# A change to a kernel

A Trainium2 kernel in Tile. Each change is traced through the code before it is run; then its result is given, and at the end why.

## The inputs

The reference program's inputs, by name, type and shape:

~~~text
L0_attn_x: float32 [16, 256, 128]
L0_attn_ln_g: float32 [128]
L0_attn_ln_b: float32 [128]
L0_attn_w_qkv: float32 [1024, 128]
L0_attn_w_out: float32 [128, 512]
L0_ffn_router_w: float32 [128, 8]
L0_ffn_router_b: float32 [8]
L0_ffn_sw1: float32 [128, 256]
L0_ffn_sb1: float32 [256]
L0_ffn_sw2: float32 [256, 128]
L0_ffn_sb2: float32 [128]
L0_ffn_rw1: float32 [8, 128, 256]
L0_ffn_rb1: float32 [8, 256]
L0_ffn_rw2: float32 [8, 256, 128]
L0_ffn_rb2: float32 [8, 128]
L1_attn_ln_w: float32 [128]
L1_attn_ln_b: float32 [128]
L1_attn_uv_w: float32 [640, 128]
L1_attn_uv_b: float32 [640]
L1_attn_gamma: float32 [2, 128]
L1_attn_beta: float32 [2, 128]
L1_attn_w: float32 [127]
L1_attn_o_w: float32 [128, 256]
L1_attn_o_b: float32 [128]
L1_ffn_gate_w: float32 [32, 128]
L1_ffn_gate_bias: float32 [32]
L1_ffn_expert_gate: float32 [32, 64, 128]
L1_ffn_expert_up: float32 [32, 64, 128]
L1_ffn_expert_down: float32 [32, 128, 64]
L1_ffn_shared_gate: float32 [128, 128]
L1_ffn_shared_up: float32 [128, 128]
L1_ffn_shared_down: float32 [128, 128]
~~~

## The kernel

This version passes the check below.

~~~python
import math
from contextlib import ExitStack
import numpy as np
import concourse.bass as bass
import concourse.tile as tile
from concourse import mybir
from concourse.masks import make_identity
from concourse._compat import with_exitstack
F32 = mybir.dt.float32
AF = mybir.ActivationFunctionType
ALU = mybir.AluOpType
AX = mybir.AxisListType
PSUM = bass.MemoryType.PSUM
P = 128
B, N, D = 16, 256, 128
T = B * N
G = 512
NG = T // G
NC = G // P
HEADS, DH = 8, 64
E0, H0 = 8, 256
E1, I1 = 32, 64
NGRP = 4
GE = E1 // NGRP
EPS = 1e-5
NEG = -3.4028234663852886e38
TAKEN = -(2.0 ** 127)
ROUTED = 2.5
VEC = {}
for _n, _k in (("ln_g", 1), ("ln_b", 1), ("sb1", 2), ("sb2", 1), ("rb1", 16), ("ln_w1", 1), ("ln_b1", 1),
               ("ub", 2), ("bb", 1), ("bsb", 1), ("g", 2), ("gs", 2), ("be", 2), ("bes", 2), ("ob", 1)):
    VEC[_n] = (sum(k for _, k in VEC.values()), _k)
NVEC = sum(k for _, k in VEC.values())
@with_exitstack
def two_layers(ctx: ExitStack, tc: tile.TileContext, a: dict, out: bass.AP):
    nc = tc.nc
    x_d = a["x"]
    const = ctx.enter_context(tc.tile_pool(name="const", bufs=1))
    keep = ctx.enter_context(tc.tile_pool(name="keep", bufs=NG + 1))
    small = ctx.enter_context(tc.tile_pool(name="small", bufs=4))
    ps = ctx.enter_context(tc.tile_pool(name="ps", bufs=6, space=PSUM))
    pacc = ctx.enter_context(tc.tile_pool(name="pacc", bufs=2, space=PSUM))
    def mm_tile(name):
        return ps.tile([P, G], F32, tag="mm", name=name)
    def acc_tile(name):
        return pacc.tile([P, G], F32, tag="acc", name=name)
    def load(name, shape, src=None, eng=None, pool=const):
        t = pool.tile(shape, F32, tag=name, name=name)
        (eng or nc.scalar).dma_start(out=t, in_=a[name] if src is None else src)
        return t
    xs = []
    for g in range(NG):
        xg = const.tile([P, NC, D], F32, tag=f"x{g}", name=f"x{g}")
        xs.append(xg)
    x_r = x_d.rearrange("(g c p) d -> g p c d", p=P, c=NC)
    nc.sync.dma_start(out=xs[0], in_=x_r[0])
    vec = load("vec", [P, NVEC])
    first = ExitStack()
    w_a = first.enter_context(tc.tile_pool(name="w_a", bufs=1))
    wv = load("wv", [P, 512], pool=w_a)
    wqk = load("wqk", [P, 512], pool=w_a)
    wqks = load("wqks", [P, 512], pool=w_a)
    cosq = load("cosq", [P, N], pool=w_a, eng=nc.sync)
    sinq = load("sinq", [P, N], pool=w_a, eng=nc.sync)
    cosk = load("cosk", [P, N], pool=w_a, eng=nc.sync)
    sink = load("sink", [P, N], pool=w_a, eng=nc.sync)
    mask = load("mask", [P, 2, N], pool=w_a, eng=nc.sync)
    wo = load("wo", [P, 4, D], pool=w_a)
    rtw = load("rtw", [P, E0])
    rtb = load("rtb", [P, NC, E0], src=a["rtb"].partition_broadcast(P))
    tie0 = load("tie0", [P, E0 * E0], src=a["tie0"].partition_broadcast(P))
    for g in range(1, NG):
        nc.sync.dma_start(out=xs[g], in_=x_r[g])
    sw1 = load("sw1", [P, H0])
    sw2 = load("sw2", [P, 2, D])
    rw1 = load("rw1", [P, E0, H0])
    rw2 = load("rw2", [P, 2 * E0, D])
    rb2 = load("rb2", [E0, D])
    sel0 = load("sel0", [E0, E0, P])
    gtw = load("gtw", [P, E1])
    gtb = load("gtb", [P, NC, E1], src=a["gtb"].partition_broadcast(P))
    tieg = load("tieg", [P, NGRP * NGRP], src=a["tieg"].partition_broadcast(P))
    def col(name, i=0):
        at = VEC[name][0] + i
        return vec[:, at : at + 1]
    ident = const.tile([P, P], F32, tag="ident", name="ident")
    make_identity(nc, ident)
    mhalf = const.tile([P, NC], F32, tag="mhalf", name="mhalf")
    nc.gpsimd.memset(mhalf, -0.5)
    w0_all = const.tile([P, NG, NC, E0], F32, tag="w0_all", name="w0_all")
    sc_all = const.tile([P, NG, NC, E1], F32, tag="sc_all", name="sc_all")
    def normalise(dst, src, name):
        st = small.tile([P, NC, 6], F32, tag="bst", name=f"bst_{name}")
        mv = small.tile([P, NC, 2], F32, tag="bmv", name=f"bmv_{name}")
        for c in range(NC):
            nc.vector.bn_stats(out=st[:, c, :], in_=src[:, c, :])
        for c in range(NC):
            nc.vector.bn_aggr(out=mv[:, c, :], in_=st[:, c, :])
        ve = small.tile([P, NC], F32, tag="bve", name=f"bve_{name}")
        nc.vector.tensor_scalar(ve, mv[:, :, 1], EPS, None, ALU.add)
        rs = small.tile([P, NC], F32, tag="brs", name=f"brs_{name}")
        nc.gpsimd.tensor_tensor(rs, ve, mhalf, ALU.pow)
        for c in range(NC):
            nc.vector.tensor_scalar(
                dst[:, c, :], src[:, c, :], mv[:, c, 0:1], rs[:, c : c + 1], ALU.subtract, ALU.mult
            )
    def transposed(src, name):
        t = mm_tile(name)
        for c in range(NC):
            nc.tensor.transpose(t[:, c * P : (c + 1) * P], src[:, c, :], ident)
        return t
    def weights_transposed(w, n, pool, name):
        t = mm_tile(f"{name}_ps")
        for c in range(NC):
            nc.tensor.transpose(t[:n, c * P : (c + 1) * P], w[:, c, :], ident)
        s = pool.tile([n, G], F32, tag=name, name=name)
        nc.vector.tensor_copy(s, t[:n, :])
        return s
    def before(rank, v, tie, n, name):
        v_o = v.unsqueeze(2).to_broadcast([P, NC, n, n])
        v_i = v.unsqueeze(3).to_broadcast([P, NC, n, n])
        gt = small.tile([P, NC, n, n], F32, tag=f"gt{n}", name=f"gt_{name}")
        eq = small.tile([P, NC, n, n], F32, tag=f"eq{n}", name=f"eq_{name}")
        nc.vector.tensor_tensor(gt, v_o, v_i, ALU.is_gt)
        nc.vector.tensor_tensor(eq, v_o, v_i, ALU.is_equal)
        nc.vector.tensor_tensor(
            eq.rearrange("p c i j -> p c (i j)"),
            eq.rearrange("p c i j -> p c (i j)"),
            tie.unsqueeze(1).to_broadcast([P, NC, n * n]),
            ALU.mult,
        )
        nc.vector.tensor_tensor(gt, gt, eq, ALU.add)
        nc.vector.tensor_reduce(rank, gt, AX.X, ALU.add)
    def route0(g, xnT):
        ps_r = mm_tile(f"rt_{g}")
        ps_r = ps_r[:, : NC * E0].rearrange("p (c e) -> p c e", e=E0)
        for c in range(NC):
            nc.tensor.matmul(ps_r[:, c, :], xnT[:, c * P : (c + 1) * P], rtw, start=True, stop=True)
        lg = small.tile([P, NC, E0], F32, tag="lg", name=f"lg_{g}")
        nc.vector.tensor_tensor(lg, ps_r, rtb, ALU.add)
        mx = small.tile([P, NC], F32, tag="rmx", name=f"rmx_{g}")
        nc.vector.tensor_reduce(mx, lg, AX.X, ALU.max)
        nc.vector.tensor_tensor(lg, lg, mx.unsqueeze(2).to_broadcast([P, NC, E0]), ALU.subtract)
        pr = small.tile([P, NC, E0], F32, tag="pr", name=f"pr_{g}")
        nc.scalar.activation(pr, lg, AF.Exp)
        sm = small.tile([P, NC], F32, tag="rsm", name=f"rsm_{g}")
        nc.vector.tensor_reduce(sm, pr, AX.X, ALU.add)
        nc.vector.reciprocal(sm, sm)
        nc.vector.tensor_tensor(pr, pr, sm.unsqueeze(2).to_broadcast([P, NC, E0]), ALU.mult)
        rk = small.tile([P, NC, E0], F32, tag="rk", name=f"rk_{g}")
        before(rk, pr, tie0, E0, f"r0_{g}")
        nc.vector.scalar_tensor_tensor(w0_all[:, g], rk, 2.0, pr, ALU.is_lt, ALU.mult)
    yTs, xnTs = [], []
    with first as pa:
        wk = pa.enter_context(tc.tile_pool(name="wkA", bufs=2))
        def prepare(g):
            xn = wk.tile([P, NC, D], F32, tag="xn", name=f"xn_{g}")
            normalise(xn, xs[g], f"a{g}")
            xh = wk.tile([P, NC, D], F32, tag="xh", name=f"xh_{g}")
            normalise(xh, xn, f"b{g}")
            t = transposed(xn, f"xnT_{g}")
            xnT = keep.tile([P, G], F32, tag="xnT", name=f"xnTs_{g}")
            nc.scalar.copy(xnT, t)
            t = transposed(xh, f"xhT_{g}")
            xhT = wk.tile([P, G], F32, tag="xhT", name=f"xhTs_{g}")
            nc.scalar.activation(xhT, t, AF.Identity, bias=col("ln_b"), scale=col("ln_g"))
            v = wk.tile([P, NC, 512], F32, tag="v", name=f"v_{g}")
            for c in range(NC):
                pv = mm_tile(f"pv_{g}_{c}")
                nc.tensor.matmul(pv, xhT[:, c * P : (c + 1) * P], wv, start=True, stop=True)
                nc.scalar.copy(v[:, c, :], pv)
            route0(g, xnT)
            xnTs.append(xnT)
            return xhT, v
        def over(t):
            return t.unsqueeze(1).to_broadcast([P, 2, N])
        def rotated(g, hp, xhT):
            h = slice(hp * P, (hp + 1) * P)
            pq = mm_tile(f"pq_{g}_{hp}")
            nc.tensor.matmul(pq, wqk[:, h], xhT, start=True, stop=True)
            pw = mm_tile(f"pw_{g}_{hp}")
            nc.tensor.matmul(pw, wqks[:, h], xhT, start=True, stop=True)
            got = []
            for what, cs, sn in (("q", cosq, sinq), ("k", cosk, sink)):
                r = wk.tile([P, 2, N], F32, tag=f"rot{what}", name=f"{what}_{g}_{hp}")
                s = wk.tile([P, 2, N], F32, tag=f"rots{what}", name=f"s{what}_{g}_{hp}")
                nc.vector.tensor_tensor(r, pq.rearrange("p (b n) -> p b n", n=N), over(cs), ALU.mult)
                nc.vector.tensor_tensor(s, pw.rearrange("p (b n) -> p b n", n=N), over(sn), ALU.mult)
                nc.gpsimd.tensor_tensor(r, r, s, ALU.add)
                got.append(r)
            return got
        def scores(q, k, b, name):
            pr = wk.tile([P, 2, 2, N], F32, tag="pr", name=f"p_{name}", bufs=3)
            mx = small.tile([P, 4], F32, tag="amx", name=f"mx_{name}")
            sm = small.tile([P, 4], F32, tag="asm", name=f"sm_{name}")
            for h in range(2):
                rows = slice(h * DH, (h + 1) * DH)
                sp = mm_tile(f"s_{name}_{h}").rearrange("p (i j) -> p i j", j=N)
                for i in range(2):
                    nc.tensor.matmul(
                        sp[:, i, :], q[rows, b, i * P : (i + 1) * P], k[rows, b, :], start=True, stop=True
                    )
                for i in range(2):
                    nc.vector.tensor_tensor_reduce(
                        out=pr[:, h, i, :], in0=sp[:, i, :], in1=mask[:, i, :], scale=1.0, scalar=NEG,
                        op0=ALU.add, op1=ALU.max, accum_out=mx[:, 2 * h + i : 2 * h + i + 1],
                    )
            nm = small.tile([P, 4], F32, tag="anm", name=f"nm_{name}")
            nc.vector.tensor_scalar(nm, mx, -1.0, None, ALU.mult)
            for n in range(4):
                row = pr[:, n // 2, n % 2, :]
                nc.scalar.activation(
                    row, row, AF.Exp, bias=nm[:, n : n + 1], scale=1.0, accum_out=sm[:, n : n + 1]
                )
            nc.vector.reciprocal(sm, sm)
            for n in range(4):
                row = pr[:, n // 2, n % 2, :]
                nc.vector.tensor_scalar(row, row, sm[:, n : n + 1], None, ALU.mult)
            return pr
        def attend(pr, v, oT, hp, b, name):
            pT = wk.tile([P, 2, 2, N], F32, tag="pT", name=f"pT_{name}")
            ot = acc_tile(f"o_{name}")
            for h in range(2):
                tp = mm_tile(f"t_{name}_{h}")
                for j in range(2):
                    for i in range(2):
                        at = j * N + i * P
                        nc.tensor.transpose(tp[:, at : at + P], pr[:, h, i, j * P : (j + 1) * P], ident)
                copy = nc.vector.tensor_copy if h else nc.scalar.copy
                copy(pT[:, h].rearrange("p j i -> p (j i)"), tp)
            for h in range(2):
                for j in range(2):
                    nc.tensor.matmul(
                        ot[h * DH : (h + 1) * DH, :N],
                        v[:, 2 * b + j, (2 * hp + h) * DH : (2 * hp + h + 1) * DH],
                        pT[:, h, j, :],
                        start=(j == 0),
                        stop=(j == 1),
                    )
            nc.scalar.copy(oT[:, hp, b * N : (b + 1) * N], ot[:, :N])
        def project(g, oT):
            yp = acc_tile(f"y0_{g}")
            for hp in range(4):
                nc.tensor.matmul(yp, wo[:, hp, :], oT[:, hp, :], start=(hp == 0), stop=(hp == 3))
            yT = keep.tile([P, G], F32, tag="yT", name=f"yT_{g}")
            nc.scalar.activation(yT, yp, AF.Identity, bias=col("sb2"))
            yTs.append(yT)
        pending = []
        ready = prepare(0)
        for g in range(NG):
            xhT, v = ready
            oT = wk.tile([P, 4, G], F32, tag="oT", name=f"oT_{g}")
            qk = rotated(g, 0, xhT)
            for hp in range(4):
                q, k = qk
                for b in range(2):
                    name = f"{g}_{hp}_{b}"
                    pr = scores(q, k, b, name)
                    if b == 0 and hp < 3:
                        qk = rotated(g, hp + 1, xhT)
                    if hp == 3 and b == 0 and g + 1 < NG:
                        ready = prepare(g + 1)
                    if pending:
                        pending.pop(0)()
                    def rest(pr=pr, v=v, oT=oT, hp=hp, b=b, name=name, g=g):
                        attend(pr, v, oT, hp, b, name)
                        if hp == 3 and b == 1:
                            project(g, oT)
                    pending.append(rest)
        for f in pending:
            f()
    late = ctx.enter_context(tc.tile_pool(name="late", bufs=1))
    uvu = load("uvu", [P, 256], pool=late, eng=nc.sync)
    uvv = load("uvv", [P, 256], pool=late, eng=nc.sync)
    uvb = load("uvb", [P, P], pool=late, eng=nc.sync)
    uvs = load("uvs", [P, P], pool=late, eng=nc.sync)
    vb = load("vb", [P, 256], src=a["vb"].partition_broadcast(P), pool=late, eng=nc.sync)
    cosr = load("cosr", [P, N], pool=late, eng=nc.sync)
    sinr = load("sinr", [P, N], pool=late, eng=nc.sync)
    biasT = load("biasT", [P, 2, N], pool=late, eng=nc.sync)
    ow = load("ow", [P, 2, D], pool=late, eng=nc.sync)
    sel1 = load("sel1", [E1, E1 // 2, P], pool=late, eng=nc.sync)
    eg = load("eg", [P, E1 // 2, P], pool=late, eng=nc.sync)
    eu = load("eu", [P, E1 // 2, P], pool=late, eng=nc.sync)
    ed = load("ed", [P, E1 // 2, D], pool=late, eng=nc.sync)
    sg = load("sg", [P, P], pool=late, eng=nc.sync)
    su = load("su", [P, P], pool=late, eng=nc.sync)
    sd = load("sd", [P, D], pool=late, eng=nc.sync)
    xhTs, xn1Ts = [], []
    with ExitStack() as pb:
        wk = pb.enter_context(tc.tile_pool(name="wkB", bufs=2))
        def finish0(g, yp):
            y = wk.tile([P, G], F32, tag="y", name=f"ys_{g}")
            nc.vector.tensor_tensor(y, yp, yTs[g], ALU.add)
            yr = y.rearrange("p (c t) -> p c t", t=P)
            t = transposed(yr, f"yt_{g}")
            nc.vector.tensor_tensor(xs[g], xs[g], t.rearrange("p (c d) -> p c d", d=D), ALU.add)
            xn = wk.tile([P, NC, D], F32, tag="xn", name=f"xn1_{g}")
            normalise(xn, xs[g], f"c{g}")
            nc.gpsimd.tensor_tensor(xs[g], xs[g], xn, ALU.add)
            xh = wk.tile([P, NC, D], F32, tag="xh", name=f"xh1_{g}")
            normalise(xh, xn, f"d{g}")
            t = transposed(xn, f"xn1T_{g}")
            xnT = keep.tile([P, G], F32, tag="xnT", name=f"xn1Ts_{g}")
            nc.scalar.copy(xnT, t)
            xn1Ts.append(xnT)
            t = transposed(xh, f"xh1T_{g}")
            xhT = keep.tile([P, G], F32, tag="yT", name=f"xh1Ts_{g}")
            nc.scalar.activation(xhT, t, AF.Identity, bias=col("ln_b1"), scale=col("ln_w1"))
            xhTs.append(xhT)
            gl = mm_tile(f"gl_{g}")
            for c in range(NC):
                nc.tensor.matmul(
                    gl[:, c * E1 : (c + 1) * E1], xnT[:, c * P : (c + 1) * P], gtw, start=True, stop=True
                )
            nc.vector.tensor_copy(sc_all[:, g].rearrange("p c e -> p (c e)"), gl[:, : NC * E1])
        last = None
        for g in range(NG):
            xnT = xnTs[g]
            wT = weights_transposed(w0_all[:, g], E0, wk, "wT0")
            yp = acc_tile(f"y1_{g}")
            nc.tensor.matmul(yp, rb2, wT, start=True, stop=False)
            queue = []
            for n in range(-1, E0):
                if n >= 0:
                    bc = mm_tile(f"bc0_{g}_{n}")
                    nc.tensor.matmul(bc, sel0[:, n, :], wT, start=True, stop=True)
                for c in range(2):
                    w1 = (sw1 if n < 0 else rw1[:, n])[:, c * P : (c + 1) * P]
                    b1 = col("sb1", c) if n < 0 else col("rb1", 2 * n + c)
                    w2 = sw2[:, c, :] if n < 0 else rw2[:, 2 * n + c, :]
                    hp = mm_tile(f"h0_{g}_{n}_{c}")
                    nc.tensor.matmul(hp, w1, xnT, start=True, stop=True)
                    h = wk.tile([P, G], F32, tag="h", name=f"h0s_{g}_{n}_{c}", bufs=4)
                    nc.scalar.activation(h, hp, AF.Gelu, bias=b1)
                    if n >= 0:
                        nc.vector.tensor_tensor(h, h, bc, ALU.mult)
                    queue.append((w2, h))
                    if len(queue) > 2:
                        w, r = queue.pop(0)
                        nc.tensor.matmul(yp, w, r, start=False, stop=False)
                if n == 0 and last is not None:
                    finish0(*last)
                    last = None
            for w, r in queue:
                nc.tensor.matmul(yp, w, r, start=False, stop=(r is queue[-1][1]))
            last = (g, yp)
        finish0(*last)
    with ExitStack() as pc:
        wk = pc.enter_context(tc.tile_pool(name="wkC", bufs=2))
        flat = sc_all.rearrange("p g c e -> p (g c e)")
        nc.scalar.activation(flat, flat, AF.Sigmoid)
        def route1(g):
            sc = sc_all[:, g]
            ch = small.tile([P, NC, E1], F32, tag="ch", name=f"ch_{g}")
            nc.vector.tensor_tensor(ch, sc, gtb, ALU.add)
            t8 = small.tile([P, NC * NGRP, 8], F32, tag="t8", name=f"t8_{g}")
            chg = ch.rearrange("p c (q e) -> p (c q) e", e=GE)
            for n in range(NC * NGRP):
                nc.vector.max(out=t8[:, n, :], in_=chg[:, n, :])
            gs = small.tile([P, NC, NGRP], F32, tag="gsum", name=f"gs_{g}")
            nc.vector.tensor_tensor(gs.rearrange("p c q -> p (c q)"), t8[:, :, 0], t8[:, :, 1], ALU.add)
            rk = small.tile([P, NC, NGRP], F32, tag="grk", name=f"grk_{g}")
            before(rk, gs, tieg, NGRP, f"r1_{g}")
            nc.vector.tensor_scalar(rk, rk, 2.0, None, ALU.is_lt)
            nc.vector.tensor_tensor(
                chg, chg, rk.rearrange("p c q -> p (c q)").unsqueeze(2).to_broadcast([P, NC * NGRP, GE]), ALU.mult
            )
            nc.vector.tensor_scalar(ch, ch, 0.0, None, ALU.add)
            m8 = small.tile([P, NC, 8], F32, tag="m8", name=f"m8_{g}")
            rp = small.tile([P, NC, E1], F32, tag="rp", name=f"rp_{g}")
            for c in range(NC):
                nc.vector.max(out=m8[:, c, :], in_=ch[:, c, :])
            for c in range(NC):
                nc.vector.match_replace(
                    out=rp[:, c, :], in_to_replace=m8[:, c, :], in_values=ch[:, c, :], imm_value=TAKEN
                )
            w = small.tile([P, NC, E1], F32, tag="w1", name=f"w1_{g}")
            nc.vector.scalar_tensor_tensor(w, rp, TAKEN, sc, ALU.is_equal, ALU.mult)
            sm = small.tile([P, NC], F32, tag="wsm", name=f"wsm_{g}")
            nc.vector.tensor_reduce(sm, w, AX.X, ALU.add)
            nc.vector.tensor_scalar(sm, sm, 1e-20, None, ALU.add)
            nc.vector.reciprocal(sm, sm)
            nc.vector.tensor_tensor(w, w, sm.unsqueeze(2).to_broadcast([P, NC, E1]), ALU.mult)
            nc.vector.tensor_scalar(w, w, ROUTED, None, ALU.mult)
            return weights_transposed(w, E1, wk, "wT1")
        def gau(g, zp):
            xhT = xhTs[g]
            u = wk.tile([P, 2, G], F32, tag="u", name=f"u_{g}", bufs=1)
            base = []
            for what, w, b in (("b", uvb, col("bb")), ("s", uvs, col("bsb"))):
                pb_ = mm_tile(f"pb{what}_{g}")
                nc.tensor.matmul(pb_, w, xhT, start=True, stop=True)
                t = wk.tile([P, G], F32, tag=f"base{what}", name=f"base{what}_{g}", bufs=1)
                nc.scalar.activation(t, pb_, AF.Silu, bias=b)
                base.append(t)
            v = wk.tile([P, NC, 256], F32, tag="v1", name=f"v1_{g}")
            for c2 in range(NC // 2):
                pv = mm_tile(f"pv1_{g}_{c2}").rearrange("p (c e) -> p c e", e=256)
                for c in range(2):
                    at = (2 * c2 + c) * P
                    nc.tensor.matmul(pv[:, c, :], xhT[:, at : at + P], uvv, start=True, stop=True)
                vv = v[:, 2 * c2 : 2 * c2 + 2, :]
                nc.vector.tensor_tensor(vv, pv, vb.unsqueeze(1).to_broadcast([P, 2, 256]), ALU.add)
                nc.scalar.activation(vv, vv, AF.Silu)
            for e in range(2):
                pu = mm_tile(f"pu_{g}_{e}")
                nc.tensor.matmul(pu, uvu[:, e * P : (e + 1) * P], xhT, start=True, stop=True)
                nc.scalar.activation(u[:, e, :], pu, AF.Silu, bias=col("ub", e))
            qk = []
            for n in range(2):
                r = wk.tile([P, 2, N], F32, tag=f"r1{n}", name=f"r1{n}_{g}")
                s = wk.tile([P, 2, N], F32, tag="r1s", name=f"r1s{n}_{g}")
                rf, sf = (t.rearrange("p b n -> p (b n)") for t in (r, s))
                nc.vector.tensor_scalar(rf, base[0], col("g", n), col("be", n), ALU.mult, ALU.add)
                nc.vector.tensor_scalar(sf, base[1], col("gs", n), col("bes", n), ALU.mult, ALU.add)
                nc.vector.tensor_tensor(r, r, cosr.unsqueeze(1).to_broadcast([P, 2, N]), ALU.mult)
                nc.gpsimd.tensor_tensor(s, s, sinr.unsqueeze(1).to_broadcast([P, 2, N]), ALU.mult)
                nc.gpsimd.tensor_tensor(r, r, s, ALU.add)
                qk.append(r)
            q, k = qk
            gated = wk.tile([P, 2, G], F32, tag="gated", name=f"gated_{g}")
            yield
            kerns = []
            for b in range(2):
                sp = mm_tile(f"s1_{g}_{b}")
                for j in range(2):
                    nc.tensor.matmul(
                        sp[:, j * N : (j + 1) * N], k[:, b, j * P : (j + 1) * P], q[:, b, :], start=True, stop=True
                    )
                kn = wk.tile([P, 2, N], F32, tag="kn", name=f"kn_{g}_{b}")
                kf = kn.rearrange("p j i -> p (j i)")
                nc.vector.scalar_tensor_tensor(
                    kf, sp, 1.0 / math.sqrt(128.0), biasT.rearrange("p j i -> p (j i)"), ALU.mult, ALU.add
                )
                nc.vector.scalar_tensor_tensor(kf, kf, 0.0, kf, ALU.max, ALU.mult)
                kerns.append(kn)
            yield
            for b in range(2):
                op = mm_tile(f"o1_{g}_{b}").rearrange("p (e i) -> p e i", i=N)
                for e in range(2):
                    for j in range(2):
                        nc.tensor.matmul(
                            op[:, e, :], v[:, 2 * b + j, e * P : (e + 1) * P], kerns[b][:, j, :],
                            start=(j == 0), stop=(j == 1),
                        )
                at = slice(b * N, (b + 1) * N)
                nc.vector.tensor_tensor(gated[:, :, at], op, u[:, :, at], ALU.mult)
            yield
            for e in range(2):
                nc.tensor.matmul(zp, ow[:, e, :], gated[:, e, :], start=False, stop=False)
            yield
        def finish1(g, zp):
            z = wk.tile([P, G], F32, tag="z", name=f"z_{g}", bufs=1)
            nc.scalar.activation(z, zp, AF.Identity, bias=col("ob"))
            t = transposed(z.rearrange("p (c t) -> p c t", t=P), f"zt_{g}")
            o = wk.tile([P, NC, D], F32, tag="o", name=f"out_{g}")
            nc.vector.tensor_tensor(o, xs[g], t.rearrange("p (c d) -> p c d", d=D), ALU.add)
            nc.sync.dma_start(out=out.rearrange("(g c p) d -> g p c d", p=P, c=NC)[g], in_=o)
        last = None
        wT = route1(0)
        for g in range(NG):
            xnT = xn1Ts[g]
            zp = acc_tile(f"z_{g}")
            queue = []
            attention = gau(g, zp)
            wT_next = None
            for n in range(-1, E1 // 2):
                wg, wu, wd = (sg, su, sd) if n < 0 else (eg[:, n, :], eu[:, n, :], ed[:, n, :])
                gp = mm_tile(f"g1_{g}_{n}")
                nc.tensor.matmul(gp, wg, xnT, start=True, stop=True)
                up = mm_tile(f"u1_{g}_{n}")
                nc.tensor.matmul(up, wu, xnT, start=True, stop=True)
                h = wk.tile([P, G], F32, tag="h1", name=f"h1_{g}_{n}", bufs=4)
                nc.scalar.activation(h, gp, AF.Silu)
                nc.vector.tensor_tensor(h, h, up, ALU.mult)
                if n >= 0:
                    bc = mm_tile(f"bc1_{g}_{n}")
                    nc.tensor.matmul(bc, sel1[:, n, :], wT, start=True, stop=True)
                    nc.vector.tensor_tensor(h, h, bc, ALU.mult)
                queue.append((wd, h))
                if len(queue) > 2:
                    w, r = queue.pop(0)
                    nc.tensor.matmul(zp, w, r, start=(n == 1), stop=False)
                if n == 0 and last is not None:
                    finish1(*last)
                if n in (2, 5, 8, 11):
                    next(attention)
                if n == 9 and g + 1 < NG:
                    wT_next = route1(g + 1)
            for w, r in queue:
                nc.tensor.matmul(zp, w, r, start=False, stop=(r is queue[-1][1]))
            wT = wT_next
            last = (g, zp)
        finish1(*last)
def _tables():
    f = np.float32
    c = {}
    inv = (f(1.0) / (10000.0 ** (np.arange(0, DH, 2) / DH)).astype(f)).astype(f)
    t = np.arange(3 * P, dtype=f)
    ang = (t[:, None] * inv[None, :]).astype(f).astype(np.float64)
    sbase = (np.arange(0, DH, 2) + 0.4 * DH) / (1.4 * DH)
    scale = sbase[None, :] ** ((t[:, None] - 192.0) / 64.0)
    def rows(m):
        return np.ascontiguousarray(np.tile(m.T, (4, 1)).astype(f))
    sign = np.repeat([-1.0, 1.0, -1.0, 1.0], 32)[:, None].astype(f)
    q, k = slice(P, 3 * P), slice(0, 2 * P)
    c["cosq"] = rows(np.cos(ang[q]) * scale[q] * DH ** -0.5)
    c["sinq"] = rows(np.sin(ang[q]) * scale[q] * DH ** -0.5) * sign
    c["cosk"] = rows(np.cos(ang[k]) / scale[k])
    c["sink"] = rows(np.sin(ang[k]) / scale[k]) * sign
    i, j = np.arange(N)[:, None], np.arange(N)[None, :]
    m = np.where(np.abs(i - j) > P, f(NEG), f(0)).astype(f)
    c["mask"] = m.reshape(2, P, N).transpose(1, 0, 2)
    inv = (10000.0 ** (np.arange(64) / 64)).astype(f)
    ang = (np.arange(N, dtype=f)[:, None] * inv[None, :]).astype(f).astype(np.float64)
    c["cosr"] = np.tile(np.cos(ang).T, (2, 1)).astype(f)
    c["sinr"] = np.concatenate([-np.sin(ang).T, np.sin(ang).T]).astype(f)
    s = np.zeros((E0, E0, P), f)
    s[np.arange(E0), np.arange(E0)] = 1
    c["sel0"] = s
    s = np.zeros((E1, E1 // 2, 2, I1), f)
    for e in range(E1):
        s[e, e // 2, e % 2] = 1
    c["sel1"] = s.reshape(E1, E1 // 2, P)
    for name, n in (("tie0", E0), ("tieg", NGRP)):
        c[name] = np.tril(np.ones((n, n), f), -1).reshape(-1)
    return {n: np.ascontiguousarray(v, dtype=f) for n, v in c.items()}
def _laid_out(v):
    d = {}
    d["x"] = v["L0_attn_x"].reshape(T, D)
    qk, vv = v["L0_attn_w_qkv"][:512], v["L0_attn_w_qkv"][512:]
    d["wqk"] = qk.T
    d["wqks"] = qk.reshape(HEADS, 2, 32, D)[:, ::-1].reshape(512, D).T
    d["wv"] = vv.T
    d["wo"] = v["L0_attn_w_out"].T.reshape(4, P, D).transpose(1, 0, 2)
    d["rtw"] = v["L0_ffn_router_w"]
    d["rtb"] = np.tile(v["L0_ffn_router_b"], (NC, 1))
    d["sw1"] = v["L0_ffn_sw1"]
    d["sw2"] = v["L0_ffn_sw2"].reshape(2, P, D).transpose(1, 0, 2)
    d["rw1"] = v["L0_ffn_rw1"].transpose(1, 0, 2)
    d["rw2"] = v["L0_ffn_rw2"].reshape(2 * E0, P, D).transpose(1, 0, 2)
    d["rb2"] = v["L0_ffn_rb2"]
    uw, ub = v["L1_attn_uv_w"], v["L1_attn_uv_b"]
    def swap(m):
        return np.concatenate([m[64:], m[:64]])
    d["uvu"], d["uvv"] = uw[:256].T, uw[256:512].T
    d["uvb"], d["uvs"] = uw[512:].T, swap(uw[512:]).T
    d["vb"] = ub[256:512]
    w = v["L1_attn_w"]
    diagonals = np.concatenate([np.repeat(w[:1], 65), w, w, np.repeat(w[126:], 192)])
    toeplitz = np.lib.stride_tricks.sliding_window_view(diagonals[::-1], N)[::-1]
    d["biasT"] = toeplitz.reshape(2, P, N).transpose(1, 0, 2)
    d["ow"] = v["L1_attn_o_w"].T.reshape(2, P, D).transpose(1, 0, 2)
    d["gtw"] = v["L1_ffn_gate_w"].T
    d["gtb"] = np.tile(v["L1_ffn_gate_bias"], (NC, 1))
    for n, src in (("eg", "expert_gate"), ("eu", "expert_up")):
        d[n] = v["L1_ffn_" + src].reshape(E1 // 2, P, D).transpose(2, 0, 1)
    d["ed"] = v["L1_ffn_expert_down"].reshape(E1 // 2, 2, D, I1).transpose(1, 3, 0, 2).reshape(P, E1 // 2, D)
    d["sg"], d["su"] = v["L1_ffn_shared_gate"].T, v["L1_ffn_shared_up"].T
    d["sd"] = v["L1_ffn_shared_down"].T
    ga, be = v["L1_attn_gamma"], v["L1_attn_beta"]
    cols = {
        "ln_g": v["L0_attn_ln_g"], "ln_b": v["L0_attn_ln_b"], "sb1": v["L0_ffn_sb1"].reshape(2, P),
        "sb2": v["L0_ffn_sb2"], "rb1": v["L0_ffn_rb1"].reshape(16, P), "ln_w1": v["L1_attn_ln_w"],
        "ln_b1": v["L1_attn_ln_b"], "ub": ub[:256].reshape(2, P), "bb": ub[512:], "bsb": swap(ub[512:]),
        "g": ga, "gs": np.stack([swap(r) for r in ga]), "be": be, "bes": np.stack([swap(r) for r in be]),
        "ob": v["L1_attn_o_b"],
    }
    d["vec"] = np.concatenate([cols[n].reshape(-1, P) for n in VEC]).T
    return {n: np.ascontiguousarray(m) for n, m in d.items()}
def kernel(**inputs):
    import concourse.bacc as _bacc
    from concourse.bass_utils import run_bass_kernel_spmd as _run
    arrays = {**_laid_out({n: np.asarray(m) for n, m in inputs.items()}), **_tables()}
    nc = _bacc.Bacc("TRN2", target_bir_lowering=False, num_devices=1)
    given, args = {}, {}
    for name, m in arrays.items():
        given[f"in_{name}_dram"] = m
        args[name] = nc.dram_tensor(f"in_{name}_dram", m.shape, mybir.dt.from_np(m.dtype), kind="ExternalInput").ap()
    got = nc.dram_tensor("out_0_dram", (T, D), F32, kind="ExternalOutput").ap()
    with tile.TileContext(nc) as tc:
        two_layers(tc, args, got)
    r = _run(nc, [given], core_ids=[0])
    return r.results[0]["out_0_dram"].reshape(B, N, D)
~~~

## The check

Each version is built for the chip and then run in the instruction-level simulator with its race detector on. The run must end, and the outputs must be finite and agree with the reference within bounds. A version can fail by a data race, a semaphore race, a deadlock, NaN or inf, wrong values, a read of memory that it has not written, or a refusal by the build. The simulator fills memory that was never written with NaN and refuses most reads of bytes that still belong to an earlier tile. Tile gives a tile its slot at its first write; tiles of one tag take their slots in the order in which the code first writes them, while other ready work may be reordered; a deadlock over slots is found when the kernel is built.

## Change 1, to the kernel above

~~~diff
--- before.py
+++ after.py
@@ -40,6 +40,7 @@
     small = ctx.enter_context(tc.tile_pool(name="small", bufs=4))
     ps = ctx.enter_context(tc.tile_pool(name="ps", bufs=6, space=PSUM))
     pacc = ctx.enter_context(tc.tile_pool(name="pacc", bufs=2, space=PSUM))
+    rows = ctx.enter_context(tc.tile_pool(name="rows", bufs=2, space=bass.MemoryType.DRAM))
     def mm_tile(name):
         return ps.tile([P, G], F32, tag="mm", name=name)
     def acc_tile(name):
@@ -76,7 +77,6 @@
     rw1 = load("rw1", [P, E0, H0])
     rw2 = load("rw2", [P, 2 * E0, D])
     rb2 = load("rb2", [E0, D])
-    sel0 = load("sel0", [E0, E0, P])
     gtw = load("gtw", [P, E1])
     gtb = load("gtb", [P, NC, E1], src=a["gtb"].partition_broadcast(P))
     tieg = load("tieg", [P, NGRP * NGRP], src=a["tieg"].partition_broadcast(P))
@@ -116,6 +116,10 @@
         s = pool.tile([n, G], F32, tag=name, name=name)
         nc.vector.tensor_copy(s, t[:n, :])
         return s
+    def stored(wT, n, name):
+        d = rows.tile([n, G], F32, tag=f"rows{n}", name=f"rows_{name}")
+        nc.sync.dma_start(out=d, in_=wT)
+        return d
     def before(rank, v, tie, n, name):
         v_o = v.unsqueeze(2).to_broadcast([P, NC, n, n])
         v_i = v.unsqueeze(3).to_broadcast([P, NC, n, n])
@@ -270,22 +274,7 @@
         for f in pending:
             f()
     late = ctx.enter_context(tc.tile_pool(name="late", bufs=1))
-    uvu = load("uvu", [P, 256], pool=late, eng=nc.sync)
-    uvv = load("uvv", [P, 256], pool=late, eng=nc.sync)
-    uvb = load("uvb", [P, P], pool=late, eng=nc.sync)
-    uvs = load("uvs", [P, P], pool=late, eng=nc.sync)
-    vb = load("vb", [P, 256], src=a["vb"].partition_broadcast(P), pool=late, eng=nc.sync)
-    cosr = load("cosr", [P, N], pool=late, eng=nc.sync)
-    sinr = load("sinr", [P, N], pool=late, eng=nc.sync)
-    biasT = load("biasT", [P, 2, N], pool=late, eng=nc.sync)
-    ow = load("ow", [P, 2, D], pool=late, eng=nc.sync)
-    sel1 = load("sel1", [E1, E1 // 2, P], pool=late, eng=nc.sync)
-    eg = load("eg", [P, E1 // 2, P], pool=late, eng=nc.sync)
-    eu = load("eu", [P, E1 // 2, P], pool=late, eng=nc.sync)
-    ed = load("ed", [P, E1 // 2, D], pool=late, eng=nc.sync)
-    sg = load("sg", [P, P], pool=late, eng=nc.sync)
-    su = load("su", [P, P], pool=late, eng=nc.sync)
-    sd = load("sd", [P, D], pool=late, eng=nc.sync)
+    spread = ctx.enter_context(tc.tile_pool(name="spread", bufs=4))
     xhTs, xn1Ts = [], []
     with ExitStack() as pb:
         wk = pb.enter_context(tc.tile_pool(name="wkB", bufs=2))
@@ -314,17 +303,39 @@
                     gl[:, c * E1 : (c + 1) * E1], xnT[:, c * P : (c + 1) * P], gtw, start=True, stop=True
                 )
             nc.vector.tensor_copy(sc_all[:, g].rearrange("p c e -> p (c e)"), gl[:, : NC * E1])
+        def weights0(g):
+            wT = weights_transposed(w0_all[:, g], E0, wk, "wT0")
+            d = stored(wT, E0, f"r0_{g}")
+            pairs = []
+            for q in range(E0 // 2):
+                bc = spread.tile([P, 2, G], F32, tag="bc", name=f"bc0_{g}_{q}")
+                nc.sync.dma_start(out=bc, in_=d[2 * q : 2 * q + 2, :].partition_broadcast(P))
+                pairs.append(bc)
+            return wT, pairs
         last = None
+        weights = weights0(0)
+        uvu = load("uvu", [P, 256], pool=late, eng=nc.sync)
+        uvv = load("uvv", [P, 256], pool=late, eng=nc.sync)
+        uvb = load("uvb", [P, P], pool=late, eng=nc.sync)
+        uvs = load("uvs", [P, P], pool=late, eng=nc.sync)
+        vb = load("vb", [P, 256], src=a["vb"].partition_broadcast(P), pool=late, eng=nc.sync)
+        cosr = load("cosr", [P, N], pool=late, eng=nc.sync)
+        sinr = load("sinr", [P, N], pool=late, eng=nc.sync)
+        biasT = load("biasT", [P, 2, N], pool=late, eng=nc.sync)
+        ow = load("ow", [P, 2, D], pool=late, eng=nc.sync)
+        eg = load("eg", [P, E1 // 2, P], pool=late, eng=nc.sync)
+        eu = load("eu", [P, E1 // 2, P], pool=late, eng=nc.sync)
+        ed = load("ed", [P, E1 // 2, D], pool=late, eng=nc.sync)
+        sg = load("sg", [P, P], pool=late, eng=nc.sync)
+        su = load("su", [P, P], pool=late, eng=nc.sync)
+        sd = load("sd", [P, D], pool=late, eng=nc.sync)
         for g in range(NG):
             xnT = xnTs[g]
-            wT = weights_transposed(w0_all[:, g], E0, wk, "wT0")
+            wT, pairs = weights
             yp = acc_tile(f"y1_{g}")
             nc.tensor.matmul(yp, rb2, wT, start=True, stop=False)
             queue = []
             for n in range(-1, E0):
-                if n >= 0:
-                    bc = mm_tile(f"bc0_{g}_{n}")
-                    nc.tensor.matmul(bc, sel0[:, n, :], wT, start=True, stop=True)
                 for c in range(2):
                     w1 = (sw1 if n < 0 else rw1[:, n])[:, c * P : (c + 1) * P]
                     b1 = col("sb1", c) if n < 0 else col("rb1", 2 * n + c)
@@ -334,6 +345,7 @@
                     h = wk.tile([P, G], F32, tag="h", name=f"h0s_{g}_{n}_{c}", bufs=4)
                     nc.scalar.activation(h, hp, AF.Gelu, bias=b1)
                     if n >= 0:
+                        bc = pairs[n // 2][:, n % 2, :]
                         nc.vector.tensor_tensor(h, h, bc, ALU.mult)
                     queue.append((w2, h))
                     if len(queue) > 2:
@@ -342,6 +354,8 @@
                 if n == 0 and last is not None:
                     finish0(*last)
                     last = None
+                if n == 2 and g + 1 < NG:
+                    weights = weights0(g + 1)
             for w, r in queue:
                 nc.tensor.matmul(yp, w, r, start=False, stop=(r is queue[-1][1]))
             last = (g, yp)
@@ -383,7 +397,18 @@
             nc.vector.reciprocal(sm, sm)
             nc.vector.tensor_tensor(w, w, sm.unsqueeze(2).to_broadcast([P, NC, E1]), ALU.mult)
             nc.vector.tensor_scalar(w, w, ROUTED, None, ALU.mult)
-            return weights_transposed(w, E1, wk, "wT1")
+            d = stored(weights_transposed(w, E1, wk, "wT1"), E1, f"r1_{g}")
+            got = []
+            pairs = d.rearrange("(n two) t -> two n t", two=2)
+            for q in range(E1 // 4):
+                bc = spread.tile([P, 2, G], F32, tag="bc", name=f"bc1_{g}_{q}")
+                for h in range(2):
+                    nc.sync.dma_start(
+                        out=bc[h * I1 : (h + 1) * I1],
+                        in_=pairs[h, 2 * q : 2 * q + 2, :].partition_broadcast(I1),
+                    )
+                got.append(bc)
+            return got
         def gau(g, zp):
             xhT = xhTs[g]
             u = wk.tile([P, 2, G], F32, tag="u", name=f"u_{g}", bufs=1)
@@ -475,9 +500,7 @@
                 nc.scalar.activation(h, gp, AF.Silu)
                 nc.vector.tensor_tensor(h, h, up, ALU.mult)
                 if n >= 0:
-                    bc = mm_tile(f"bc1_{g}_{n}")
-                    nc.tensor.matmul(bc, sel1[:, n, :], wT, start=True, stop=True)
-                    nc.vector.tensor_tensor(h, h, bc, ALU.mult)
+                    nc.vector.tensor_tensor(h, h, wT[n // 2][:, n % 2, :], ALU.mult)
                 queue.append((wd, h))
                 if len(queue) > 2:
                     w, r = queue.pop(0)
@@ -516,13 +539,6 @@
     ang = (np.arange(N, dtype=f)[:, None] * inv[None, :]).astype(f).astype(np.float64)
     c["cosr"] = np.tile(np.cos(ang).T, (2, 1)).astype(f)
     c["sinr"] = np.concatenate([-np.sin(ang).T, np.sin(ang).T]).astype(f)
-    s = np.zeros((E0, E0, P), f)
-    s[np.arange(E0), np.arange(E0)] = 1
-    c["sel0"] = s
-    s = np.zeros((E1, E1 // 2, 2, I1), f)
-    for e in range(E1):
-        s[e, e // 2, e % 2] = 1
-    c["sel1"] = s.reshape(E1, E1 // 2, P)
     for name, n in (("tie0", E0), ("tieg", NGRP)):
         c[name] = np.tril(np.ones((n, n), f), -1).reshape(-1)
     return {n: np.ascontiguousarray(v, dtype=f) for n, v in c.items()}
~~~

### Trace

1. The hunks, in order.
- A DRAM pool `rows`, `bufs=2`, is opened next to the PSUM pools.
- `sel0` (const, 4096 bytes per partition) goes.
- `stored` makes a DRAM tile `[n, G]`, tag `rows8` or `rows32`, and writes it by a sync DMA.
- The `late` loads leave their place; `sel1` (8192 bytes) goes; pool `spread`, `bufs=4`, comes in.
- `weights0` makes `wT0`, a DRAM copy and four `bc` tiles `[P, 2, G]`. The `late` loads now follow `weights0(0)`.
- The per-expert PSUM `bc` and its selector matmul go; `pairs[n // 2][:, n % 2, :]` replaces them. `weights0(g + 1)` is called at `n == 2`.
- `route1` returns eight `bc` tiles, each filled by two DMAs of 64 partitions.
- The second layer multiplies by `wT[n // 2][:, n % 2, :]`.
- The host tables `sel0` and `sel1` go.

2. Names. Does any surviving line read `sel0` or `sel1`? Both matmuls that used them are removed along with the tables. `scores` assigns `rows = slice(...)`, but that name is local to `scores`; `stored` reads the pool from the enclosing function. `pairs`, `d` and `got` are locals of their helpers, or set once per trip by `wT, pairs = weights`. Since `weights` is rebound at `n == 2` while `pairs` is not, experts 3 to 7 still read this group's tiles. Closed.

3. First-layer indices. `d` is `[8, 512]`. `d[2 * q : 2 * q + 2, :].partition_broadcast(P)` has shape `[128, 2, 512]`, the shape of `bc`. For n=0: pair 0, half 0, row 0. For n=5: pair 2, half 1, row 5. For n=7: pair 3, half 1, row 7. The old selector put row n on all partitions, so the values match.

4. Second-layer indices. `d.rearrange("(n two) t -> two n t", two=2)` gives `[2, 16, 512]`, element (h, n) being row 2n+h. For q=3, h=1 the source is rows 13 and 15, broadcast to `[64, 2, 512]` and written to `bc[64:128]`. The old table set `s[e, e // 2, e % 2] = 1`, so for n=6 partitions 64 to 127 carried expert 13. The new read at n=6 is tile 3, half 0, row 13 there and row 12 on partitions 0 to 63. At n=15, tile 7, half 1 holds rows 30 and 31. These agree, and the two DMAs together fill all 128 partitions.

5. Operand legality. The DMAs go SBUF to DRAM and DRAM to SBUF from the sync queue, fp32 on both sides, with neither cast nor accumulate. The zero step is on the source only; the Trainium skill's DMA page allows a repeated source and objects only to a repeated destination. Partition movement on the SBUF side is in dim 0. The multiply takes two SBUF inputs, both starting at partition 0, so the two-quadrant case does not arise.

6. DRAM round trip. Could the broadcast read `d` before its write lands? Sync queue order alone would not protect it: the same page says a later DMA may read stale data and that the wait must be on the first one's completion semaphore. Here `d` is a pool tile, and both write and read are traced accesses of it, including through the rearranged view, so a wait is generated for that dependency. `wT0` and `wT1` have two slots and are held until the stored DMA (and, for `wT0`, the `rb2` matmul) finishes.

7. Slots of `bc` in the first layer. `weights0(0)` fills slots 0 to 3. At g=0, n=2, tiles 4 to 7 are requested. Tile 4 needs slot 0, whose last reader is the multiply of n=1, already written in the code. Tiles 5, 6, 7 wait for n=3, 5, 7. Is anything those multiplies need behind the waiting sync DMAs? They need matmuls, Gelu and PSUM slots; the `late` loads are unrelated to them, and `finish0` issues no DMA. At g=7 nothing is requested. No cycle.

8. Slots of `bc` in the second layer. `route1(0)` asks for eight tiles of a four-slot tag before any has a reader in the code. Does that block for ever? Tiles 0 to 3 take slots freed by the first layer's group 7. Tile 4 waits for the multiply at n=1, tile 7 for n=7. Those readers use tiles 0 to 3 only. While tile 4's DMA waits, tensor, scalar and vector work can continue, because no instruction of trips 0 to 7 consumes tiles 4 to 7. At n=9, `route1(1)` asks for tiles 8 to 15: tile 8 needs tile 4, whose last read is n=9; tile 11 needs tile 7, read at n=15; tile 12 needs tile 8, read at g=1, n=1.

9. The sync queue in that loop. In code order it holds the eight `bc` tiles of g, then `out` of g-1, then `stored` of g+1. Tile 7 of g waits for n=7 of g. Could that multiply wait for the `out` DMA behind it? The add into `o` of g-1 at n=0 needs the slot of g-3, whose DMA stands ahead of tile 7. `z` is released by the transposes. `stored` of g+1 comes after n=9 of g and is needed only by g+1. Even with a strictly in-order queue the chain moves forward, so the eight-on-four suspicion closes.

10. Removed matmuls. The selector matmuls were complete `start=True, stop=True` groups in their own `mm` tiles; their removal lowers the demand for PSUM and leaves `yp` and `zp` flags unchanged: `rb2` still starts `yp`, and `n == 1` still starts `zp`.

11. Space. Widest point is the third phase, in bytes per partition. const without `sel0`: 42240. keep: 9×2×2048 = 36864. small: 4×5504 = 22016. late without `sel1`: 35328. spread: 4×4096 = 16384. wkC: `wT1` 4096, `u` 4096, bases 4096, `v1` 8192, `r10`/`r11` 8192, `r1s` 4096, `gated` 8192, `kn` 4096, `z` 2048, `o` 4096, `h1` 8192, in all 59392. The sum is 212224.

12. Step 11 left out padding. At 32 bytes, `vec` and `mhalf` gain 16 each, and eight 16-byte tags in small gain 16×4 each, 512. That gives 212768. The Trainium skill's SBUF page gives 224 KiB less 16 KiB, about 208 KiB, or 212992. It fits by 224 bytes; the builder's own small constants are not printed. The first phase is near 197400 and shrinks.

13. Moved loads. `late` tiles are first written before their readers in the third phase, and their pool stays open until the end. Opening `spread` and `wkB` before those writes is like `const`, which receives tiles after later pools open; the bytes belong to `late`.

14. Weighing. No ordering, index or slot fault was found. The narrowest point is the space total, a refusal only if unprinted constants exceed 224 bytes. The riskiest new access is the broadcast read of `d` after `nc.sync.dma_start(out=d, in_=wT)`, closed because `d = rows.tile(...)` is a traced tile. The forecast is a pass.

Verdict before the run: it passes the check (chance of passing: 77 in 100).

### Result

The version passed the check. It also gave the right result on a Trainium2 chip.

## Why change 1 passed

A near version was refused by the build:

~~~text
ValueError: Not enough space for pool "wkC" with 58 kb per partition, max_allocated=0 in MemoryType.SB. There was 34.0625 kb per partition left
  Pool allocated at kernel.py:365
  line 600, in kernel: two_layers(tc, args, got)
~~~

From that version to this one (the hunks that bear on the fault; 2 others are left out):

~~~diff
--- before.py
+++ after.py
@@ -275,20 +275,5 @@
             f()
     late = ctx.enter_context(tc.tile_pool(name="late", bufs=1))
-    spread = ctx.enter_context(tc.tile_pool(name="spread", bufs=5))
-    uvu = load("uvu", [P, 256], pool=late, eng=nc.sync)
-    uvv = load("uvv", [P, 256], pool=late, eng=nc.sync)
-    uvb = load("uvb", [P, P], pool=late, eng=nc.sync)
-    uvs = load("uvs", [P, P], pool=late, eng=nc.sync)
-    vb = load("vb", [P, 256], src=a["vb"].partition_broadcast(P), pool=late, eng=nc.sync)
-    cosr = load("cosr", [P, N], pool=late, eng=nc.sync)
-    sinr = load("sinr", [P, N], pool=late, eng=nc.sync)
-    biasT = load("biasT", [P, 2, N], pool=late, eng=nc.sync)
-    ow = load("ow", [P, 2, D], pool=late, eng=nc.sync)
-    eg = load("eg", [P, E1 // 2, P], pool=late, eng=nc.sync)
-    eu = load("eu", [P, E1 // 2, P], pool=late, eng=nc.sync)
-    ed = load("ed", [P, E1 // 2, D], pool=late, eng=nc.sync)
-    sg = load("sg", [P, P], pool=late, eng=nc.sync)
-    su = load("su", [P, P], pool=late, eng=nc.sync)
-    sd = load("sd", [P, D], pool=late, eng=nc.sync)
+    spread = ctx.enter_context(tc.tile_pool(name="spread", bufs=4))
     xhTs, xn1Ts = [], []
     with ExitStack() as pb:
@@ -322,16 +307,30 @@
             wT = weights_transposed(w0_all[:, g], E0, wk, "wT0")
             d = stored(wT, E0, f"r0_{g}")
-            halves = []
-            for q in range(2):
-                bc = spread.tile([P, E0 // 2, G], F32, tag="bc", name=f"bc0_{g}_{q}")
-                e = slice(q * E0 // 2, (q + 1) * E0 // 2)
-                nc.sync.dma_start(out=bc, in_=d[e, :].partition_broadcast(P))
-                halves.append(bc)
-            return wT, halves
+            pairs = []
+            for q in range(E0 // 2):
+                bc = spread.tile([P, 2, G], F32, tag="bc", name=f"bc0_{g}_{q}")
+                nc.sync.dma_start(out=bc, in_=d[2 * q : 2 * q + 2, :].partition_broadcast(P))
+                pairs.append(bc)
+            return wT, pairs
         last = None
         weights = weights0(0)
+        uvu = load("uvu", [P, 256], pool=late, eng=nc.sync)
+        uvv = load("uvv", [P, 256], pool=late, eng=nc.sync)
+        uvb = load("uvb", [P, P], pool=late, eng=nc.sync)
+        uvs = load("uvs", [P, P], pool=late, eng=nc.sync)
+        vb = load("vb", [P, 256], src=a["vb"].partition_broadcast(P), pool=late, eng=nc.sync)
+        cosr = load("cosr", [P, N], pool=late, eng=nc.sync)
+        sinr = load("sinr", [P, N], pool=late, eng=nc.sync)
+        biasT = load("biasT", [P, 2, N], pool=late, eng=nc.sync)
+        ow = load("ow", [P, 2, D], pool=late, eng=nc.sync)
+        eg = load("eg", [P, E1 // 2, P], pool=late, eng=nc.sync)
+        eu = load("eu", [P, E1 // 2, P], pool=late, eng=nc.sync)
+        ed = load("ed", [P, E1 // 2, D], pool=late, eng=nc.sync)
+        sg = load("sg", [P, P], pool=late, eng=nc.sync)
+        su = load("su", [P, P], pool=late, eng=nc.sync)
+        sd = load("sd", [P, D], pool=late, eng=nc.sync)
         for g in range(NG):
             xnT = xnTs[g]
-            wT, halves = weights
+            wT, pairs = weights
             yp = acc_tile(f"y1_{g}")
             nc.tensor.matmul(yp, rb2, wT, start=True, stop=False)
@@ -400,15 +399,15 @@
             nc.vector.tensor_scalar(w, w, ROUTED, None, ALU.mult)
             d = stored(weights_transposed(w, E1, wk, "wT1"), E1, f"r1_{g}")
-            quarters = []
+            got = []
             pairs = d.rearrange("(n two) t -> two n t", two=2)
-            for q in range(4):
-                bc = spread.tile([P, 4, G], F32, tag="bc", name=f"bc1_{g}_{q}")
+            for q in range(E1 // 4):
+                bc = spread.tile([P, 2, G], F32, tag="bc", name=f"bc1_{g}_{q}")
                 for h in range(2):
                     nc.sync.dma_start(
                         out=bc[h * I1 : (h + 1) * I1],
-                        in_=pairs[h, 4 * q : 4 * q + 4, :].partition_broadcast(I1),
+                        in_=pairs[h, 2 * q : 2 * q + 2, :].partition_broadcast(I1),
                     )
-                quarters.append(bc)
-            return quarters
+                got.append(bc)
+            return got
         def gau(g, zp):
             xhT = xhTs[g]
~~~

The place nearest to breaking is SBUF space when `wkC` opens. At that point `const`, `keep`, `small`, `late` and `spread` are all still allocated. The line that keeps it right is `spread = ctx.enter_context(tc.tile_pool(name="spread", bufs=4))`, together with `bc = spread.tile([P, 2, G], F32, tag="bc", ...)`. One tile is 2×512×4 = 4096 bytes per partition, so the pool takes 16384 bytes.

The near version had `bufs=5` and `[P, 4, G]`, which is 5×8192 = 40960 bytes, 24 KiB more. Its message says `wkC` needs 58 kb and 34.0625 kb were left. Adding back 24 KiB gives 58.0625, so the passing version fits by 0.0625 KiB, or 64 bytes. The rule comes from the message: a pool must fit in what the open pools leave.

The smaller ring must still turn. `route1` fills eight tiles through four slots. Tile 4 takes the slot of tile 0, whose last reader is `nc.vector.tensor_tensor(h, h, wT[n // 2][:, n % 2, :], ALU.mult)` at n=1. That multiply needs none of tiles 4 to 7, so no cycle forms. Both the simulator and the chip run ended correctly.

The trace in hindsight. The forecast was right. Steps 7 to 9 and 11 decided it: the four-slot ring moves forward, and the pools fit. Step 11's 212224 and its 59392 for `wkC` recount exactly; 59392 is the message's 58 kb.

Step 12 is false in "It fits by 224 bytes": the message's 34.0625 plus the 24 KiB saved leaves 58.0625 against 58, so 64 bytes remain. Step 12 itself left the builder's constants open; the other 160 bytes are not printed.

The result settles the space doubt and the ring. Step 6 rested on the generated wait for the DRAM tile; the correct run on the chip is consistent with it.

To carry over. When a change adds a rotating pool that stays open into a later phase, multiply tile bytes by `bufs`, add every pool open at the widest phase, then check that each slot's last reader does not need a tile still waiting for that slot.
